# A change to a kernel

A Trainium2 kernel in raw Bass. Each change is traced through the code before it is run; then its result is given, and at the end why.

## The inputs

From the reference program:

~~~python
kernel_name = 'mk_gnn_preln_d4_gnn_r32_1f10a5'
~~~

The reference program's inputs, by name, type and shape:

~~~text
x: float32 [3125, 32]
src: int32 [53125]
dst: int32 [53125]
edge_attr_16: float32 [53125, 16]
edge_type_20: int32 [53125]
L0_gnn_V1: float32 [8, 32, 32]
L0_gnn_a1: float32 [20, 8]
L0_gnn_loop1: float32 [32, 32]
L0_gnn_b1: float32 [32]
L0_gnn_V2: float32 [8, 32, 32]
L0_gnn_a2: float32 [20, 8]
L0_gnn_loop2: float32 [32, 32]
L0_gnn_b2: float32 [32]
L2_gnn_W1f: float32 [80, 64]
L2_gnn_b1f: float32 [64]
L2_gnn_W2f: float32 [64, 32]
L2_gnn_b2f: float32 [32]
L2_gnn_W1b: float32 [80, 64]
L2_gnn_b1b: float32 [64]
L2_gnn_W2b: float32 [64, 32]
L2_gnn_b2b: float32 [32]
L2_gnn_W1n: float32 [64, 64]
L2_gnn_b1n: float32 [64]
L2_gnn_W2n: float32 [64, 32]
L2_gnn_b2n: float32 [32]
L3_gnn_Wq: float32 [32, 32]
L3_gnn_Wk: float32 [32, 32]
L3_gnn_Wv: float32 [32, 32]
L3_gnn_Wo: float32 [32, 32]
~~~

## The kernel

This version passes the check below. Parts that the changes do not touch are left out, as marked.

~~~python
from contextlib import ExitStack
import concourse.bass as bass
from concourse import mybir
ALU = mybir.AluOpType
ACT = mybir.ActivationFunctionType
F32 = mybir.dt.float32
BF16 = mybir.dt.bfloat16
F16 = mybir.dt.float16
I32 = mybir.dt.int32
U32 = mybir.dt.uint32
AX_X = mybir.AxisListType.X
P = 128
N = 3125
# ... lines 14 to 16 left out
F = 32
FE = 16
HID = 64
HEADS, DH = 4, 8
LN_EPS = 1e-5
NB = (N + P - 1) // P
NP_ = NB * P
LAST = N - (NB - 1) * P
EP = P
EC = (E + P - 1) // P
FULL = EC - 1
REST = E - P * FULL
G = 8
BUFS = 5
T = ((E - NB) // P + NB + BUFS * G - 1) // (BUFS * G) * (BUFS * G)
# ... lines 32 to 38 stand in the diff
class Steps:
    def __init__(self, eng, sem, base=0):
        self.eng, self.sem, self.base, self.count = eng, sem, base, 0
    def done(self, instruction):
        instruction.then_inc(self.sem, 1)
        self.count += 1
        self.eng.wait_ge(self.sem, self.base + self.count)
def pipeline(eng, rounds, step, lag):
    for i in range(rounds):
        for k in range(BUFS):
            step(i, k)
    for k in range(lag):
# ... lines 51 to 57 left out
def load_aligned(eng, unused, regs, table, first):
    before = first % 4
    eng.load(unused[0:before] + regs, table[:, first - before:first + len(regs)])
# ... lines 61 to 68 left out
def build(nc, a, out):
    ctx = ExitStack()
    def sb(stack, name, shape, dt=F32):
        return stack.enter_context(nc.sbuf_tensor(name, shape, dt))
    def ps(stack, name, shape, dt=F32):
        return stack.enter_context(nc.psum_tensor(name, shape, dt))
    taken = []
    def sem(stack, name):
        taken.append(stack.enter_context(nc.semaphore(name)))
        return taken[-1]
    def clear_semaphores():
        with nc.Block() as block:
            @block.gpsimd
            def _(pool):
                numbers = sorted(x.num for x in taken)
                first = numbers[0]
                for n, following in zip(numbers, numbers[1:] + [None]):
                    if following != n + 1:
                        pool.sem_clear(range(first, n + 1))
                        first = following
        taken.clear()
    with ctx:
# ... lines 91 to 98 left out
        s = {
            "ident": sb(ctx, "ident", [P, P]),
# ... lines 101 to 111 left out
            "dcol": sb(ctx, "dst_columns", [1, 2, T], I32),
            "last_tile": sb(ctx, "last_tiles", [1, NB], I32),
# ... lines 114 to 118 left out
            "end": sb(ctx, "block_ends", [P, T]),
# ... lines 120 to 124 left out
        with ExitStack() as with_records:
            s["rec"] = sb(with_records, "records", [P, T, REC])
            with ExitStack() as first:
                s["idx_msg"] = sb(first, "message_indices", [P, T], U32)
                s["w_term"] = sb(first, "w_rel_term", [F, R, F])
                second = relation_weights(a, s, sb, sem, first, 2)
# ... lines 131 to 133 left out
            with ExitStack() as st:
                front, parts = flow_front(nc, a, s, sb, sem, st)
                sum_layer(nc, a, s, d, sb, ps, sem, parts)
                flow_layer(nc, a, s, d, sb, ps, sem, front)
        clear_semaphores()
        attention_layer(nc, a, s, d, out, sb, ps, sem)
def nodes_in(sp, tile, dram, signal):
    sp.dma_start(tile[:, 0:(NB - 1) * F].rearrange("p (b f) -> p b f", f=F),
                 dram[0:(NB - 1) * P, :].rearrange("(b p) f -> p b f", p=P)).then_inc(signal, 16)
    sp.dma_start(tile[0:LAST, (NB - 1) * F:NB * F], dram[(NB - 1) * P:N, :]).then_inc(signal, 16)
def sort_edges(nc, a, s, d, sb, ps, sem, second):
    with ExitStack() as st:
        stage = sb(st, "stage", [EP, EC, REC])
        dst = sb(st, "dst_in", [EP, EC], I32)
        src = sb(st, "src_in", [EP, EC], I32)
        typ = s["dstl"][:].bitcast(I32)[:, 0:EC]
        row = sb(st, "sorted_row", [EP, EC], U32)
# ... lines 151 to 153 left out
        with ExitStack() as st2:
# ... lines 155 to 157 left out
            tmp, tmp2 = (s[n][:].bitcast(I32)[:, 0:EC] for n in ("end", "keep"))
# ... lines 159 to 162 left out
            toti = sb(st2, "total_counts_int", [EP, NB], I32)
# ... lines 164 to 183 left out
            with nc.Block() as block:
                @block.sync
                def _(sp):
# ... lines 187 to 203 left out
                    sp.dma_start(d["sorted"][0:T * P, :].rearrange("(p t) w -> p (t w)", p=P),
                                 s["rec"][:].rearrange("p t w -> p (t w)")).then_inc(pads, 16)
# ... lines 206 to 208 left out
                def _(pool):
                    pool.memset(s["ident"][:], 0.0).then_inc(consts, 1)
# ... lines 211 to 222 left out
                    for m in (s["ident"], s["identb"]):
# ... lines 224 to 227 left out
                    pool.memset(s["rec"][:], 0.0).then_inc(recs, 1)
                    pool.wait_ge(recs, 1)
                    pool.memset(s["rec"][:, :, DSTL:DSTL + 1], -1.0).then_inc(recs, 1)
                @block.scalar
                def _(act):
                    act.wait_ge(staged, 96)
                    act.copy(stage[:, :, SRC], src[:]).then_inc(records_staged, 1)
                    act.copy(stage[:, :, TYPE], typ[:]).then_inc(records_staged, 1)
                @block.vector
                def _(dve):
# ... lines 238 to 274 left out
                    dve.tensor_scalar(past, tno, uptoc[:, 0:1], None, ALU.is_ge).then_inc(tmap, 1)
# ... lines 276 to 301 left out
                def _(pe):
# ... lines 303 to 305 left out
                    pe.matmul(pcnt[:, NB:2 * NB], below[0:EP, :], cnt[:], start=False, stop=True,
                              skip_group_check=True).then_inc(counts_ready, 1)
# ... lines 308 to 313 left out
        with ExitStack() as st2:
            sent = s["moved"]["sort"]
            front = table_stage(nc, a, s, d, sb, ps, sem, st2, 1, W, w_ready)
# ... lines 317 to 343 left out
def block_limits(s, sb, ps, sem, st):
    dblk = sb(st, "tile_blocks", [1, T])
    edge = sb(st, "block_edges", [1, 2 * T])
    po = [ps(st, f"p_limits{i}", [P, BANK]) for i in range(2)]
    vs, ready, rep = (sem(st, f"limits_{n}") for n in ("steps", "ready", "replicated"))
# ... lines 349 to 357 left out
        dve.tensor_copy(s["end"][:], po[1][:, 0:T])
        dve.tensor_scalar(s["keep"][:], s["begin"][:], 0.0, None, ALU.is_equal)
        dve.tensor_copy(s["anyt"][:], po[0][:, T:T + NB])
    def pe_part(pe):
        pe.wait_ge(ready, 1)
        pe.matmul(po[0][:, 0:T], s["ones"][0:1, :], edge[:, 0:T], start=True, stop=True)
        pe.matmul(po[0][:, T:T + NB], s["ones"][0:1, :], s["any_tile"][:], start=False, stop=True,
                  skip_group_check=True)
        pe.matmul(po[1][:, 0:T], s["ones"][0:1, :], edge[:, T:2 * T], start=True, stop=True).then_inc(rep, 1)
    return {"dve": dve_part, "pe": pe_part}
PARTS = 4
PT_ = T // PARTS
assert PT_ * PARTS == T and PT_ % 11 == 0
def edge_indices(s, d, sb, sem, st):
    f = sb(st, "index_scratch", [P, T])
    back = [sem(st, f"records_back{c}") for c in range(PARTS)]
    vs, ready = (sem(st, f"index_{n}") for n in ("steps", "ready"))
    def sp_part(sp):
        rows = d["sorted"][0:T * P, :].rearrange("(p t) w -> p t w", p=P)
        for c in range(PARTS):
            sl = slice(c * PT_, (c + 1) * PT_)
            sp.dma_start(s["rec"][:, sl, :].rearrange("p t w -> p (t w)"), rows[:, sl, :].rearrange("p t w -> p (t w)"))\
                .then_inc(back[c], 16)
    def dve_part(dve):
        v = Steps(dve, vs)
        for c in range(PARTS):
            sl = slice(c * PT_, (c + 1) * PT_)
            dve.wait_ge(back[c], 16)
            v.done(dve.tensor_scalar(f[:, sl], s["rec"][:, sl, SRC], float(R), None, ALU.mult))
            dve.tensor_tensor(s["idx_msg"][:, sl], f[:, sl], s["rec"][:, sl, TYPE], ALU.add).then_inc(ready, 1)
# ... lines 388 to 393 left out
def norm_vector(dve, s, v, ln_var, ln_std):
# ... lines 395 to 402 left out
    dve.tensor_scalar(stat[:, 1, :], stat[:, 0, :], 1.0 / F, LN_EPS, ALU.mult, ALU.add).then_inc(ln_var, 1)
    dve.wait_ge(ln_std, 1)
    v.done(dve.reciprocal(stat[:, 3, :], stat[:, 2, :]))
    v.done(dve.scalar_tensor_tensor(out=h3, in0=c3, scalar=0.0, in1=bc(3), op0=ALU.max, op1=ALU.mult))
def norm_scalar(act, s, ln_var, ln_std):
    act.wait_ge(ln_var, 1)
    act.activation(s["stat"][:, 2, :], s["stat"][:, 1, :], ACT.Sqrt).then_inc(ln_std, 1)
def transpose_nodes(pe, s, pt, h_ready, turned, taken):
    pe.wait_ge(h_ready, 1)
    for c in range((NB + 3) // 4):
        if c >= 2:
            pe.wait_ge(taken, c - 1)
# ... lines 415 to 417 left out
        last.then_inc(turned, 1)
def copy_transposed(eng, copy, s, pt, turned, taken):
    for c in range((NB + 3) // 4):
        n = min(4 * P, NP_ - 4 * P * c)
        eng.wait_ge(turned, c + 1)
        copy(s["hT"][0:F, 4 * P * c:4 * P * c + n], pt[c % 2][0:F, 0:n]).then_inc(taken, 1)
TURNS = (NB + 3) // 4
def relation_weights(a, s, sb, sem, st, layer):
    V = sb(st, f"basis{layer}", [F, NBASIS, F])
    coef = sb(st, f"coef{layer}", [F, R * NBASIS])
    W = sb(st, f"w_rel{layer}", [F, R, F])
    Wt = s["w_term"]
    w_in, wstep, w_ready = (sem(st, f"{n}{layer}") for n in ("w_in", "wsteps", "w_ready"))
    def load(sp):
        sp.dma_start(V[:], a[f"L0_gnn_V{layer}"].rearrange("b i o -> i b o")).then_inc(w_in, 16)
        sp.dma_start(coef[:], a[f"L0_gnn_a{layer}"].rearrange("(z r) b -> z (r b)", z=1)
                     .to_broadcast([F, R * NBASIS])).then_inc(w_in, 16)
    def make(eng):
        w = Steps(eng, wstep)
        eng.wait_ge(w_in, 32)
# ... lines 438 to 447 left out
def table_stage(nc, a, s, d, sb, ps, sem, st, layer, W, w_ready):
# ... lines 449 to 451 left out
    py = [[ps(st, f"p_message{layer}{i}{j}", [P, BANK]) for j in range(2)] for i in range(2)]
    x_in, x_zeroed = (sem(st, f"{n}{layer}") for n in ("x_in", "x_zeroed"))
    h_ready, vs, ln_var, ln_std = (sem(st, f"{n}{layer}") for n in ("h_ready", "vsteps", "ln_var", "ln_std"))
    turned, taken, made = (sem(st, f"{n}{layer}") for n in ("turned", "taken", "messages_made"))
# ... lines 456 to 468 left out
    def dve_part(dve, beside=lambda b: None):
# ... lines 470 to 475 left out
        dve.sem_inc(h_ready, 1)
# ... lines 477 to 483 left out
    def act_part(act, beside=lambda b: None):
        if layer == 1:
            norm_scalar(act, s, ln_var, ln_std)
        for b in range(NB):
# ... lines 488 to 490 left out
            act.copy(y[b % 2][:, half:2 * half], py[b % 2][1][:, 0:half]).then_inc(got[1], 1)
            beside(b)
    def pe_part(pe):
        transpose_nodes(pe, s, pt, h_ready, turned, taken)
        pe.wait_ge(taken, TURNS)
# ... lines 496 to 512 left out
CHUNKS = (T + P - 1) // P
FIFTHS = 5
def edge_rows(s, d, sb, sem, st, pt):
    srcf = sb(st, "source_centred", [P, T])
    typf = sb(st, "type_float", [P, T])
    turned = [sb(st, f"{n}_turned", [P, CHUNKS, P], F16) for n in ("src", "type")]
    ready, done, copied, out = (sem(st, f"edge_rows_{n}") for n in ("ready", "done", "copied", "out"))
    def dve_part(dve):
        dve.tensor_scalar(srcf[:], s["rec"][:, :, SRC], float(-MIDDLE), None, ALU.add).then_inc(ready, 1)
        dve.tensor_copy(typf[:], s["rec"][:, :, TYPE]).then_inc(ready, 1)
# ... lines 523 to 536 left out
    def sp_part(sp):
        full = T // P
        for i, n in enumerate(("src_rows", "type_rows")):
            sp.wait_ge(copied, i + 1)
            sp.dma_start(d[n][0:full * P, :].rearrange("(c p) e -> p c e", p=P),
                         turned[i][:, 0:full, :]).then_inc(out, 16)
            sp.dma_start(d[n][full * P:T, :], turned[i][0:T - full * P, full, :]).then_inc(out, 16)
        sp.wait_ge(out, 64)
    return {"dve": dve_part, "pe": pe_part, "sp": sp_part}
def add_up_pass(nc, a, s, d, sb, ps, sem, k, init, finish):
    name = f"rel{k}"
    with ExitStack() as st:
        acc = ps(st, f"{name}_acc", [P, 2 * BANK])
        parts = init(st, acc)
        with ExitStack() as st1:
# ... lines 552 to 579 left out
            with nc.Block() as block:
# ... lines 581 to 692 left out
                def _(act):
                    for g in range(RGROUPS):
# ... lines 695 to 697 left out
                        act.copy(gT[g % 2][:], pp[g % 2][0:3 * F, 0:RW]).then_inc(pick_taken, 1)
# ... lines 699 to 704 left out
                def _(pe):
# ... lines 706 to 710 left out
                    def add(g, t, rhs):
# ... lines 712 to 766 left out
def clear_acc(pe, s, zeros, banks):
    for bank in banks:
        pe.matmul(bank, s["identb"][0:1, :], zeros[0:1, :].bitcast(BF16)[:, 0:BANK], start=True, stop=True,
                  skip_group_check=True)
def relational_layers(nc, a, s, d, sb, ps, sem, second):
# ... lines 772 to 787 left out
    def after_first(st, acc):
        with ExitStack() as st2:
            front = table_stage(nc, a, s, d, sb, ps, sem, st2, 2, W, w_ready)
            with nc.Block() as block:
                @block.vector
                def _(dve):
# ... lines 794 to 796 left out
                    front["dve"](dve)
                block.sync(front["sp"])
                block.scalar(front["act"])
                block.tensor(front["pe"])
# ... lines 801 to 805 left out
def residual_norm(nc, s, d, sb, ps, sem, tag, acc):
    with ExitStack() as st:
        vs, ln_var, ln_std, h_ready, h_out = (sem(st, f"{n}_{tag}") for n in
                                              ("res_steps", "ln_var", "ln_std", "h_ready", "h_out"))
        with nc.Block() as block:
            @block.vector
            def _(dve):
                v = Steps(dve, vs)
                v.done(dve.tensor_tensor(s["x"][:], acc[:, 0:NB * F], s["x"][:], ALU.add))
                norm_vector(dve, s, v, ln_var, ln_std)
                dve.sem_inc(h_ready, 1)
            @block.scalar
            def _(act):
                norm_scalar(act, s, ln_var, ln_std)
            @block.sync
            def _(sp):
                sp.wait_ge(h_ready, 1)
                sp.dma_start(d["nodes"].rearrange("(b p) f -> p b f", p=P),
                             s["h"][:].rearrange("p (b f) -> p b f", f=F)).then_inc(h_out, 16)
                sp.wait_ge(h_out, 16)
def sum_layer(nc, a, s, d, sb, ps, sem, more):
# ... lines 827 to 829 left out
    GT = G - PT
    with ExitStack() as st:
        zeros = sb(st, "sum_zeros", [1, BANK])
# ... lines 833 to 835 left out
        zeroed, vs = (sem(st, f"sum_{n}") for n in ("zeroed", "steps"))
        with ExitStack() as st2:
# ... lines 838 to 842 left out
            turned = [sb(st2, f"sum_picked_turned{b}", [3 * F, PT * P], BF16) for b in range(2)]
# ... lines 844 to 853 left out
            with nc.Block() as block:
# ... lines 855 to 877 left out
                def _(dve):
                    v = Steps(dve, vs)
                    dve.memset(zeros[:], 0.0).then_inc(zeroed, 1)
# ... lines 881 to 886 left out
                    def onehots(out, first, n):
                        return dve.tensor_tensor(out, lanes[:].unsqueeze(1).to_broadcast([P, n, P]),
                                                 s["dstl"][:, first:first + n].unsqueeze(2).to_broadcast([P, n, P]),
                                                 ALU.is_equal)
                    def sources(g, lo, hi):
                        for c in range(lo, hi):
# ... lines 893 to 895 left out
                    for g in range(rounds * bufs):
# ... lines 897 to 900 left out
                        for n in range(FIFTHS):
# ... lines 902 to 904 left out
                            if n < FIFTHS - 2:
                                lo, hi = (x * GT // (FIFTHS - 2) for x in (n, n + 1))
                                onehots(hot[b][:, lo:hi, :], g * G + lo, hi - lo)
# ... lines 908 to 912 left out
                def _(act):
                    for g in range(rounds * bufs):
# ... lines 915 to 917 left out
                        act.copy(turned[g % 2][:], pp[g % 2][0:3 * F, 0:PT * P]).then_inc(pick_taken, 1)
# ... lines 919 to 921 left out
                        act.copy(picked[g % 2][:], pt[:, 0:PT * 3 * F]).then_inc(turn_taken, 1)
                @block.tensor
                def _(pe):
                    pe.wait_ge(zeroed, 2)
                    clear_acc(pe, s, zeros, [acc[:, 0:BANK], acc[:, BANK:2 * BANK]])
                    regs = [[pe.alloc_register(f"sum_col{i}{t}") for t in range(G)] for i in range(3)]
                    unused = [pe.alloc_register(f"sum_unused{i}") for i in range(3)]
                    def add(g, t, hot, rhs):
                        col = pe.snap(regs[g % 3][t], min_val=0, max_val=(NB - 1) * F)
                        for x in rhs:
                            last = pe.matmul(acc[:, bass.ds(col, F)], hot, x, start=False, stop=True,
                                             skip_group_check=True)
# ... lines 934 to 943 left out
                    def gathered_rows(g):
# ... lines 945 to 947 left out
                        for t in range(GT):
                            last = add(g, t, hot[b][:, t, :], [rows[b][:, t, :]])
                        last.then_inc(rows_used, 1)
                    def turn(g):
                        pe.wait_ge(pick_taken, g + 1)
                        if g >= 1:
                            pe.wait_ge(turn_taken, g)
                        for t in range(PT):
                            last = pe.transpose(pt[:, t * 3 * F:(t + 1) * 3 * F], turned[g % 2][:, t * P:(t + 1) * P],
                                                s["identb"][0:3 * F, 0:3 * F])
                        last.then_inc(turn_done, 1)
                    def picked_rows(g):
                        pe.wait_ge(hot_ready, g + 1)
                        pe.wait_ge(turn_taken, g + 1)
                        for t in range(PT):
                            last = add(g, GT + t, hotb[g % bufs][:, t, :],
# ... lines 964 to 967 left out
                    for g in range(groups):
                        if g + 1 < groups:
                            pick(g + 1)
                        turn(g)
                        if g >= 1:
                            picked_rows(g - 1)
                        if g == groups - 1:
                            picked_rows(g)
                        gathered_rows(g)
            residual_norm(nc, s, d, sb, ps, sem, "b", acc)
def to_row(ap):
    return ap.rearrange("(z f) -> z f", z=1)
XW = 2 * F + FE + 1
def flow_front(nc, a, s, sb, sem, st):
    f = {
# ... lines 983 to 1000 stand in the diff
        w1f, w1b = a["L2_gnn_W1f"], a["L2_gnn_W1b"]
        for rows, frm, bwd in ((0, F, 0), (F, 0, F)):
            sp.dma_start(W1[rows:rows + F, 0:HID], w1f[frm:frm + F, :]).then_inc(w_in, 16)
            sp.dma_start(W1[rows:rows + F, HID:2 * HID], w1b[bwd:bwd + F, :]).then_inc(w_in, 16)
        sp.dma_start(W1[2 * F:2 * F + FE, 0:HID], w1f[2 * F:2 * F + FE, :]).then_inc(w_in, 16)
        sp.dma_start(W1[2 * F:2 * F + FE, HID:2 * HID], w1b[2 * F:2 * F + FE, :]).then_inc(w_in, 16)
        sp.dma_start(W1[XW - 1:XW, 0:HID], to_row(a["L2_gnn_b1f"])).then_inc(w_in, 16)
# ... lines 1008 to 1037 stand in the diff
                  allow_small_or_imprecise_dtypes=True).then_inc(const, 1)
    return f, {"sp": sp_part, "dve": dve_part, "pool": pool_part}
def flow_layer(nc, a, s, d, sb, ps, sem, front):
    G = 4
# ... lines 1042 to 1049 stand in the diff
        with ExitStack() as st2:
            hot = [sb(st2, f"flow_onehot{b}", [P, G, P], BF16) for b in range(BUFS)]
            X = [sb(st2, f"flow_x{b}", [P, G, XW]) for b in range(BUFS)]
            OT = sb(st2, "flow_onehot_turned", [P, G, P], BF16)
            hs = sb(st2, "flow_h_stack", [P, NB, 3, F], BF16)
            XT = sb(st2, "flow_x_turned", [XW, G * P])
            H = sb(st2, "flow_hidden", [2 * HID, G * P])
            M = [sb(st2, f"flow_messages{b}", [P, 3, G, 2 * F]) for b in range(BUFS)]
            S = [sb(st2, f"flow_by_q{b}", [P, G, 3, 4 * F], BF16) for b in range(BUFS)]
            J = [sb(st2, f"flow_onehot_j{b}", [P, G, QJ], BF16) for b in range(BUFS)]
            pOT = ps(st2, "p_onehot_turned", [P, 2 * BANK], BF16)
            pXT = ps(st2, "p_x_turned", [P, BANK])
            pH = ps(st2, "p_hidden", [P, BANK])
            pQ = ps(st2, "p_dst_rows", [P, BANK])
            (h_parts, vs, hot_ready, used, ot_done, ot_copied, q_done, q_copied, ea_copied, xt_done,
             xt_copied, h_done, hid_ready, m_done, ms, msg_ready, m_taken) = (
                sem(st2, f"flow_{n}") for n in
                ("h_parts", "steps", "hot_ready", "used", "ot_done", "ot_copied", "q_done",
                 "q_copied", "ea_copied", "xt_done", "xt_copied", "h_done", "hid_ready", "m_done", "mstep",
                 "msg_ready", "m_taken"))
            gathered = s["moved"]["flow"]
            with nc.Block() as block:
# ... lines 1072 to 1082 left out
                def _(dve):
                    v = Steps(dve, vs)
# ... lines 1085 to 1096 left out
                    def source_onehot(g, b, t):
                        dve.tensor_scalar(J[b][:, t, :], iotaj[:], srcj[:, bass.ds(g * G + t, 1)], None, ALU.is_equal)
                    def destinations(i, g, b):
                        dve.wait_ge(xt_done, g + 1)
                        dve.wait_ge(q_done, g + 1)
                        dve.tensor_reduce(X[b][:, :, F:2 * F], pQ[:, 0:3 * G * F]
                                          .rearrange("p (t k f) -> p t f k", k=3, f=F), AX_X, ALU.add)\
                            .then_inc(q_copied, 1)
                    def messages(i, g, b):
                        dve.wait_ge(m_done, g + 1)
                        dve.tensor_tensor(M[b][:, 0], pH[:, 0:2 * G * F].rearrange("p (t f) -> p t f", f=2 * F),
                                          b2[:].unsqueeze(1).to_broadcast([P, G, 2 * F]), ALU.add).then_inc(m_taken, 1)
# ... lines 1109 to 1120 left out
                        for k in range(3):
                            if k == 2:
                                dve.wait_ge(ms, g * MS + MS)
                            last = dve.tensor_tensor(
                                S[b][:, :, k, :].rearrange("p t (q f) -> p t q f", q=4),
                                top(M[b][:, k])[:, :, F:2 * F].unsqueeze(2).to_broadcast([P, G, 4, F]),
                                qm[:, bass.ds(g * G, G), :].unsqueeze(3).to_broadcast([P, G, 4, F]), ALU.mult)
# ... lines 1128 to 1135 left out
                def _(act):
                    def edges(i, g, b):
                        act.wait_ge(xt_done, g + 1)
                        act.copy(X[b][:, :, 2 * F:XW], s["rec"][:, bass.ds(g * G, G), 0:FE + 1]).then_inc(ea_copied, 1)
                    def onehots(i, g, b):
                        act.wait_ge(ot_done, g + 1)
                        act.copy(OT[:].rearrange("p t e -> p (t e)"), pOT[:, 0:G * P]).then_inc(ot_copied, 1)
                    def hidden(i, g, b):
                        act.wait_ge(h_done, g + 1)
                        act.activation(H[:], pH[:], ACT.Relu).then_inc(hid_ready, 1)
                    def inputs(i, g, b):
                        act.wait_ge(xt_done, g + 1 + BUFS)
                        act.copy(XT[:], pXT[0:XW, :]).then_inc(xt_copied, 1)
                    def step(i, k):
                        stage(onehots, i, k, 0)
                        stage(hidden, i, k, 1)
# ... lines 1152 to 1155 left out
                def _(pe):
# ... lines 1157 to 1172 left out
                    def turn_inputs(i, g, b):
# ... lines 1174 to 1176 left out
                        for t in range(G):
                            last = pe.transpose(pXT[0:XW, t * P:(t + 1) * P], X[b][:, t, :], s["ident"][:])
                        last.then_inc(xt_done, 1)
                    def first_products(i, g, b):
                        pe.wait_ge(xt_copied, g + 1)
                        pe.wait_ge(m_taken, g + 1)
                        pe.matmul(pH[:], W1[:], XT[:], start=True, stop=True).then_inc(h_done, 1)
                    def second_products(i, g, b):
                        pe.wait_ge(hid_ready, g + 1)
                        for t in range(G):
                            last = pe.matmul(pH[:, 2 * t * F:2 * (t + 1) * F], H[:, t * P:(t + 1) * P], W2[:],
                                             start=True, stop=True)
                        last.then_inc(m_done, 1)
                    def add_up(i, g, b, products):
                        if products[0] == 0:
                            pe.wait_ge(msg_ready, g + 1)
                        for n in products:
                            t, k = divmod(n, 3)
                            pe.matmul(accF[:, bass.ds(cols[b, t], F)], hot[b][:, t, :], top(M[b][:])[:, k, t, 0:F],
                                      start=False, stop=True, skip_group_check=True)
                            for lo, hi in ((0, BANK), (BANK, QJ)):
                                last = pe.matmul(accB[:, lo:hi], S[b][:, t, k, :],
                                                 J[b][:, t, lo:hi], start=False, stop=True, skip_group_check=True)
# ... lines 1200 to 1202 left out
                    pe.sem_inc(used, BUFS)
                    pe.sem_inc(xt_done, BUFS)
                    pe.sem_inc(m_taken, 1)
                    clear_acc(pe, s, zeros, [x[:, i * BANK:(i + 1) * BANK] for x in (accF, accB) for i in range(2)])
                    def step(i, k):
                        stage(turn_onehots, i, k, 0)
                        stage(first_products, i, k, 1)
                        stage(add_up, i, k, 3, (0, 1, 2))
                        stage(second_products, i, k, 1)
                        stage(pick_destinations, i, k, 0)
                        stage(add_up, i, k, 3, (3, 4, 5, 6, 7, 8, 9))
                        stage(turn_inputs, i, k, 0)
# ... lines 1215 to 1252 stand in the diff
                        act.activation(HT[0:HID, 4 * P * c:4 * P * c + n], po[0:HID, (c % 2) * BANK:(c % 2) * BANK + n],
                                       ACT.Relu, bias=bn1[:, 0:1]).then_inc(h_ready, 1)
                    norm_scalar(act, s, ln_var, ln_std)
                @block.gpsimd
                def _(pool):
# ... lines 1258 to 1287 stand in the diff
                        last = pe.matmul(po[:, b * F:(b + 1) * F], HT[:, b * P:(b + 1) * P], Wn2[:],
                                         start=True, stop=True)
                    last.then_inc(o_done, 1)
def attention_layer(nc, a, s, d, out, sb, ps, sem):
    with ExitStack() as st:
        q = sb(st, "att_q_parts", [P, 3, NB * F])
        Wo = sb(st, "att_wo", [F, F])
        tmax = sb(st, "tile_max", [P, T, HEADS])
        O = sb(st, "tile_sums", [P, T, OW])
        pick = sb(st, "att_pick", [3 * G * HEADS, G, P], BF16)
        only = sb(st, "att_head_rows", [3 * G * HEADS, HEADS])
        negb = sb(st, "att_mask_bias", [P, 1])
        w_in = sem(st, "att_weights_in")
        with ExitStack() as st2:
# ... lines 1302 to 1307 left out
            turned, taken, q_done, q_taken, kv_out, kv_taken, h_ready, pre = (
                sem(st2, f"att_{n}") for n in
                ("turned", "taken", "qkv_done", "q_taken", "kv_out", "kv_taken", "h_ready", "prepared"))
            with nc.Block() as block:
# ... lines 1312 to 1326 left out
                def _(sp):
                    for i, n in enumerate(("Wq", "Wk", "Wv")):
                        sp.dma_start(Wp[:, i * F:(i + 1) * F], a[f"L3_gnn_{n}"]).then_inc(w_in, 16)
                    sp.dma_start(Wo[:], a["L3_gnn_Wo"]).then_inc(w_in, 16)
                    sp.wait_ge(kv_taken, TURNS)
# ... lines 1332 to 1335 left out
                def _(dve):
                    dve.sem_inc(h_ready, 1)
                    copy_transposed(dve, dve.tensor_copy, s, pt, turned, taken)
                    for c in range(TURNS):
# ... lines 1340 to 1344 left out
                        dve.tensor_scalar(q[:, 0, 4 * F * c:4 * F * c + F * n].rearrange("p (b f) -> p b f", b=n),
                                          pp[c % 2][:, 0:3 * F * n].rearrange("p (b f) -> p b f", b=n)[:, :, 0:F],
                                          float(DH) ** -0.5, None, ALU.mult).then_inc(q_taken, 1)
                    dve.wait_ge(q_taken, TURNS)
# ... lines 1349 to 1351 left out
                    dve.tensor_reduce(only[:], heads[:], AX_X, ALU.add)
                @block.tensor
                def _(pe):
                    transpose_nodes(pe, s, pt, h_ready, turned, taken)
                    pe.wait_ge(taken, TURNS)
                    pe.wait_ge(w_in, 64)
                    for c in range(TURNS):
# ... lines 1359 to 1365 left out
        with ExitStack() as st2:
# ... lines 1367 to 1384 left out
            (indexed, hot_ready, go, ot_done, ot_copied, q_done, vs, parts_ready, parts_turned, parts_copied,
             score_done, max_ready, rows_done, gap_ready, e_ready, msg_ready, o_done, o_copied, max_kept, go_pe,
             tparts_ready, mparts_ready, ts, mst, row_ready) = (
                sem(st2, f"attp_{n}") for n in
                ("indexed", "hot_ready", "waits", "ot_done", "ot_copied", "q_done", "steps", "parts_ready",
                 "parts_turned", "parts_copied", "score_done", "max_ready", "rows_done", "gap_ready", "e_ready",
                 "msg_ready", "o_done", "o_copied", "max_kept", "tensor_waits",
# ... lines 1392 to 1394 left out
            with nc.Block() as block:
# ... lines 1396 to 1407 left out
                def _(dve):
# ... lines 1409 to 1411 left out
                    def onehots(i, g, b):
                        dve.wait_ge(o_done, g + 1)
# ... lines 1414 to 1417 left out
                    def scores(i, g, b):
                        v = Steps(dve, vs, g * VS)
                        dve.wait_ge(gathered[b], i * (16 * G) + 16 * G)
                        dve.wait_ge(q_done, g + 1)
                        v.done(dve.tensor_tensor(prod[:], pQ[:, 0:G * F].rearrange("p (t f) -> p t f", f=F),
                                                 KV[b][:, :, 0:F], ALU.mult))
                        v.done(dve.tensor_reduce(sc[b][:, 0].rearrange("p t h -> p (t h)"),
                                                 prod[:].rearrange("p t (h e) -> p (t h) e", e=DH), AX_X, ALU.add))
# ... lines 1426 to 1437 left out
                    def gaps(i, g, b):
                        dve.wait_ge(rows_done, g + 1)
                        dve.tensor_reduce(rowmax[:], pO[:, 0:3 * G * HEADS]
                                          .rearrange("p (t k h) -> p t h k", k=3, h=HEADS), AX_X, ALU.add)\
# ... lines 1442 to 1444 left out
                    def messages(i, g, b):
                        dve.wait_ge(e_ready, g + 1)
                        v = Steps(dve, mst, g * 2)
                        v.done(dve.tensor_tensor(msg[b][:, 0, :, 0:F].rearrange("p t (h e) -> p t h e", e=DH),
                                                 KV[b][:, :, F:2 * F].rearrange("p t (h e) -> p t h e", e=DH),
                                                 msg[b][:, 0, :, F:OW].unsqueeze(3).to_broadcast([P, G, HEADS, DH]),
                                                 ALU.mult))
# ... lines 1452 to 1463 left out
                def _(act):
                    def masks(i, g, b):
                        act.wait_ge(ot_done, g + 1)
                        flat = lambda x: x[:].rearrange("p t e -> p (t e)")
                        act.copy(flat(OT[b]), pOT[:]).then_inc(ot_copied, 1)
# ... lines 1469 to 1479 left out
                    def keep_maxima(i, g, b):
                        act.wait_ge(max_ready, g * G + G + PR)
                        act.copy(tmax[:, bass.ds(g * G, G), :], tm[b][:, 0]).then_inc(max_kept, 1)
                    def keep_sums(i, g, b):
                        act.wait_ge(o_done, g + 1 + BUFS)
# ... lines 1485 to 1495 left out
                def _(pe):
# ... lines 1497 to 1535 left out
                    def add_up(i, g, b):
# ... lines 1537 to 1541 left out
                        last.then_inc(o_done, 1)
                    pe.sem_inc(o_done, BUFS)
# ... lines 1544 to 1559 left out
        with ExitStack() as st2:
            begin, end, keep, anyt = (s[n] for n in ("begin", "end", "keep", "anyt"))
# ... lines 1562 to 1569 left out
            po = ps(st2, "p_att_out", [P, 2 * BANK])
            vs, gap, wexp, att_ready, turned, taken, o_done, x_ready, x_out = (
                sem(st2, f"join_{n}") for n in ("steps", "gap_ready", "exp_ready",
# ... lines 1573 to 1575 left out
            with nc.Block() as block:
                @block.vector
                def _(dve):
# ... lines 1579 to 1610 left out
                    for c in range(TURNS):
                        n = min(4, NB - 4 * c) * P
                        dve.wait_ge(turned, c + 1)
                        dve.tensor_copy(aT[:, 4 * P * c:4 * P * c + n], pt[c % 2][0:F, 0:n]).then_inc(taken, 1)
                    dve.wait_ge(o_done, 1)
                    dve.tensor_tensor(s["x"][:], po[:, 0:NB * F], s["x"][:], ALU.add).then_inc(x_ready, 1)
# ... lines 1617 to 1621 left out
                def _(pe):
                    def outputs(c):
                        pe.wait_ge(taken, c + 1)
# ... lines 1625 to 1629 left out
                    for c in range(TURNS):
                        if c >= 2:
                            pe.wait_ge(taken, c - 1)
# ... lines 1633 to 1635 left out
                        last.then_inc(turned, 1)
                        if c >= 1:
                            outputs(c - 1)
                    outputs(TURNS - 1).then_inc(o_done, 1)
                @block.sync
                def _(sp):
                    sp.wait_ge(x_ready, 1)
                    sp.dma_start(out[0:(NB - 1) * P, :].rearrange("(b p) f -> p b f", p=P),
                                 s["x"][:, 0:(NB - 1) * F].rearrange("p (b f) -> p b f", f=F)).then_inc(x_out, 16)
                    sp.dma_start(out[(NB - 1) * P:N, :], s["x"][0:LAST, (NB - 1) * F:NB * F]).then_inc(x_out, 16)
# ... lines 1646 to 1658 left out
        array = np.ascontiguousarray(inputs[name])
# ... lines 1660 to 1664 left out
~~~

## The check

Each version is built for the chip and then run in the instruction-level simulator with its race detector on. The run must end, and the outputs must be finite and agree with the reference within bounds. A version can fail by a data race, a semaphore race, a deadlock, NaN or inf, wrong values, a read of memory that it has not written, or a refusal by the build. The simulator fills memory that was never written with NaN and refuses most reads of bytes that still belong to an earlier tile. The race detector takes semaphore waits and drains, with what follows from them, as order. Queue order serves between TensorE's matmuls and transposes, except in the row-tile case below; on another engine it does not order a compute instruction's write after an earlier compute instruction's read, whatever the distance. It also counts as data races, when nothing orders them, two engines on one PSUM bank and 32-partition quadrant, reads included; two matmuls from different row tiles of one tiling mode into one bank and quadrant; and two Pool instructions in which different Q7 cores both read or both write the same 16 partitions, the cores being counted from each operand's start partition. A wait on an engine's compute instruction covers its earlier compute instructions. Most reads of SBUF or PSUM bytes last written under another tensor's name are refused, padding included.

## Change 1, to the kernel above

~~~diff
--- before.py
+++ after.py
@@ -32,7 +32,7 @@
 ROUNDS = T // G // BUFS
 ONE, DSTL, SRC, TYPE, REC = FE, FE + 1, FE + 2, FE + 3, FE + 4
 SB = 4
-QJ = (NB // 4) * P + LAST
+QJ = (N + 3) // 4
 NEG = -1.0e30
 OW = F + HEADS
 BANK = 512
@@ -983,18 +983,17 @@
         "W1": sb(st, "flow_w1", [XW, 2 * HID]),
         "W2": sb(st, "flow_w2", [2 * HID, 2 * F]),
         "b2": sb(st, "flow_b2", [P, 2 * F]),
-        "Wn1": sb(st, "node_w1", [2 * F, HID]),
+        "Wn1": sb(st, "node_w1", [F, HID]),
+        "Wn1b": sb(st, "node_w1_backward", [P, 4, HID]),
         "bn1": sb(st, "node_b1", [HID, 1]),
         "Wn2": sb(st, "node_w2", [HID + 1, F]),
-        "total": sb(st, "flow_total", [P, NB, 2 * F]),
+        "total": sb(st, "flow_total", [P, NB, F]),
         "zeros": sb(st, "flow_zeros", [1, BANK]),
         "iotaj": sb(st, "iota_j", [P, QJ], F16),
         "srcj": sb(st, "source_j", [P, T]),
         "qm": sb(st, "source_q_mask", [P, T, 4], BF16),
     }
-    si = sb(st, "source_int", [P, T], I32)
-    si2 = sb(st, "source_int2", [P, T], I32)
-    sf = sb(st, "source_q", [P, T])
+    sf = [sb(st, f"source_q{i}", [P, T]) for i in range(3)]
     w_in, w_zero, steps, const = (sem(st, f"flow_{n}") for n in ("weights_in", "w2_zeroed", "front_steps", "iota_made"))
     def sp_part(sp):
         W1, W2, b2 = f["W1"], f["W2"], f["b2"]
@@ -1008,30 +1007,31 @@
         sp.dma_start(W1[XW - 1:XW, HID:2 * HID], to_row(a["L2_gnn_b1b"])).then_inc(w_in, 16)
         sp.dma_start(b2[:, 0:F], to_row(a["L2_gnn_b2f"]).to_broadcast([P, F])).then_inc(w_in, 16)
         sp.dma_start(b2[:, F:2 * F], to_row(a["L2_gnn_b2b"]).to_broadcast([P, F])).then_inc(w_in, 16)
-        sp.dma_start(f["Wn1"][:], a["L2_gnn_W1n"]).then_inc(w_in, 16)
+        sp.wait_ge(w_zero, 2)
+        sp.dma_start(f["Wn1"][:], a["L2_gnn_W1n"][0:F, :]).then_inc(w_in, 16)
+        for q in range(4):
+            sp.dma_start(f["Wn1b"][q * F:(q + 1) * F, q, :], a["L2_gnn_W1n"][F:2 * F, :]).then_inc(w_in, 16)
         sp.dma_start(f["bn1"][:], a["L2_gnn_b1n"].rearrange("(p z) -> p z", z=1)).then_inc(w_in, 16)
         sp.dma_start(f["Wn2"][0:HID, :], a["L2_gnn_W2n"]).then_inc(w_in, 16)
         sp.dma_start(f["Wn2"][HID:HID + 1, :], to_row(a["L2_gnn_b2n"])).then_inc(w_in, 16)
-        sp.wait_ge(w_zero, 1)
         sp.dma_start(W2[0:HID, 0:F], a["L2_gnn_W2f"]).then_inc(w_in, 16)
         sp.dma_start(W2[HID:2 * HID, F:2 * F], a["L2_gnn_W2b"]).then_inc(w_in, 16)
-        sp.wait_ge(w_in, 16 * 16)
+        sp.wait_ge(w_in, 16 * 20)
     def dve_part(dve):
         v = Steps(dve, steps)
         dve.memset(f["W2"][:], 0.0).then_inc(w_zero, 1)
+        dve.memset(f["Wn1b"][:], 0.0).then_inc(w_zero, 1)
         v.done(dve.memset(f["zeros"][:], 0.0))
         v.done(dve.memset(f["total"][:], 0.0))
-        v.done(dve.tensor_copy(si[:], s["rec"][:, :, SRC]))
-        v.done(dve.tensor_scalar(si2[:], si[:], 9, 7, ALU.arith_shift_right, ALU.logical_shift_left))
-        v.done(dve.tensor_copy(sf[:], si2[:]))
-        v.done(dve.tensor_scalar(si2[:], si[:], P - 1, None, ALU.bitwise_and))
-        v.done(dve.tensor_copy(f["srcj"][:], si2[:]))
-        v.done(dve.tensor_tensor(f["srcj"][:], f["srcj"][:], sf[:], ALU.add))
-        v.done(dve.tensor_scalar(si2[:], si[:], 7, None, ALU.arith_shift_right))
-        v.done(dve.tensor_scalar(si2[:], si2[:], 3, None, ALU.bitwise_and))
-        v.done(dve.tensor_copy(sf[:], si2[:]))
+        source = s["rec"][:, :, SRC]
+        v.done(dve.tensor_scalar(sf[0][:], source, float(QJ), None, ALU.is_ge))
+        for i in (1, 2):
+            v.done(dve.scalar_tensor_tensor(out=sf[i][:], in0=source, scalar=float((i + 1) * QJ), in1=sf[i - 1][:],
+                                            op0=ALU.is_ge, op1=ALU.add))
+        dve.scalar_tensor_tensor(out=f["srcj"][:], in0=sf[2][:], scalar=float(-QJ), in1=source,
+                                 op0=ALU.mult, op1=ALU.add)
         for q in range(4):
-            dve.scalar_tensor_tensor(out=f["qm"][:, :, q], in0=sf[:], scalar=float(q), in1=s["rec"][:, :, ONE],
+            dve.scalar_tensor_tensor(out=f["qm"][:, :, q], in0=sf[2][:], scalar=float(q), in1=s["rec"][:, :, ONE],
                                      op0=ALU.is_equal, op1=ALU.mult)
     def pool_part(pool):
         pool.iota(f["iotaj"][:], pattern=[[1, QJ]], base=0, channel_multiplier=0,
@@ -1042,8 +1042,8 @@
     rounds = T // G // BUFS
     stage = stages(rounds)
     with ExitStack() as st:
-        W1, W2, b2, Wn1, bn1, Wn2, total, zeros, iotaj, srcj, qm = (
-            front[n] for n in ("W1", "W2", "b2", "Wn1", "bn1", "Wn2", "total", "zeros", "iotaj", "srcj", "qm"))
+        W1, W2, b2, Wn1, Wn1b, bn1, Wn2, total, zeros, iotaj, srcj, qm = (
+            front[n] for n in ("W1", "W2", "b2", "Wn1", "Wn1b", "bn1", "Wn2", "total", "zeros", "iotaj", "srcj", "qm"))
         back = sb(st, "backward_sums", [P, QJ])
         accF = ps(st, "flow_acc_fwd", [P, 2 * BANK])
         accB = ps(st, "flow_acc_bwd", [P, 2 * BANK])
@@ -1215,38 +1215,32 @@
                         stage(add_up, i, k, 3, (10, 11))
                     pipeline(pe, rounds, step, 3)
         with ExitStack() as st2:
-            FT = [sb(st2, f"flow_total_turned{i}", [2 * F, 4 * P]) for i in range(2)]
+            FT = [sb(st2, f"flow_total_turned{i}", [F, 4 * P]) for i in range(2)]
             HT = sb(st2, "node_hidden", [HID + 1, TURNS * 4 * P])
             px = [ps(st2, f"p_node{i}", [P, BANK]) for i in range(2)]
             po = ps(st2, "p_node_out", [P, 2 * BANK])
-            vs, b_ready, b_turned, b_taken, t_turned, t_taken, h_done, h_ready, o_done, ln_var, ln_std, x_ready, h_out = (
-                sem(st2, f"node_{n}") for n in ("steps", "back_ready", "back_turned", "back_taken", "turned", "taken",
+            vs, b_ready, f_ready, t_turned, t_taken, h_done, h_ready, o_done, ln_var, ln_std, x_ready, h_out = (
+                sem(st2, f"node_{n}") for n in ("steps", "back_ready", "forward_ready", "turned", "taken",
                                                 "hidden_done", "hidden_ready", "out_done", "ln_var", "ln_std",
                                                 "x_ready", "h_out"))
             with nc.Block() as block:
                 @block.vector
                 def _(dve):
                     v = Steps(dve, vs)
-                    dve.tensor_copy(back[:], accB[:, 0:QJ]).then_inc(b_ready, 1)
-                    v.done(dve.tensor_copy(total[:, :, 0:F], accF[:, 0:NB * F].rearrange("p (b f) -> p b f", f=F)))
-                    for c in range(TURNS):
-                        n = P if c < TURNS - 1 else LAST
-                        q = min(4, NB - 4 * c)
-                        dve.wait_ge(b_turned, c + 1)
-                        dve.tensor_copy(total[0:n, 4 * c:4 * c + q, F:2 * F],
-                                        px[c % 2][0:n, 0:q * F].rearrange("p (b f) -> p b f", f=F)).then_inc(b_taken, 1)
+                    dve.tensor_copy(total[:], accF[:, 0:NB * F].rearrange("p (b f) -> p b f", f=F)).then_inc(f_ready, 1)
                     for c in range(TURNS):
                         n = min(4, NB - 4 * c) * P
                         dve.wait_ge(t_turned, c + 1)
                         if c >= 2:
                             dve.wait_ge(h_done, c - 1)
-                        dve.tensor_copy(FT[c % 2][:, 0:n], px[c % 2][0:2 * F, 0:n]).then_inc(t_taken, 1)
+                        dve.tensor_copy(FT[c % 2][:, 0:n], px[c % 2][0:F, 0:n]).then_inc(t_taken, 1)
                     dve.wait_ge(o_done, 1)
                     v.done(dve.scalar_tensor_tensor(out=s["x"][:], in0=po[:, 0:NB * F], scalar=0.0, in1=s["x"][:],
                                                     op0=ALU.max, op1=ALU.add))
                     norm_vector(dve, s, v, ln_var, ln_std)
                 @block.scalar
                 def _(act):
+                    act.copy(back[:], accB[:, 0:QJ]).then_inc(b_ready, 1)
                     for c in range(TURNS):
                         n = min(4, NB - 4 * c) * P
                         act.wait_ge(h_done, c + 1)
@@ -1258,30 +1252,36 @@
                     pool.memset(HT[HID:HID + 1, :], 1.0).then_inc(x_ready, 1)
                 @block.tensor
                 def _(pe):
-                    pe.wait_ge(b_ready, 1)
-                    for c in range(TURNS):
-                        n = P if c < TURNS - 1 else LAST
-                        if c >= 2:
-                            pe.wait_ge(b_taken, c - 1)
-                        pe.transpose(px[c % 2][0:n, 0:P], back[:, c * P:c * P + n], s["ident"][:]).then_inc(b_turned, 1)
-                    pe.wait_ge(b_taken, TURNS)
+                    pe.wait_ge(f_ready, 1)
                     def turn(c):
                         if c >= 2:
                             pe.wait_ge(t_taken, c - 1)
                         for b in range(4 * c, min(4 * c + 4, NB)):
-                            last = pe.transpose(px[c % 2][0:2 * F, (b % 4) * P:(b % 4 + 1) * P], total[:, b, :],
+                            last = pe.transpose(px[c % 2][0:F, (b % 4) * P:(b % 4 + 1) * P], total[:, b, :],
                                                 s["ident"][:])
                         last.then_inc(t_turned, 1)
-                    turn(0)
-                    for c in range(TURNS):
-                        if c + 1 < TURNS:
-                            turn(c + 1)
+                    def hidden(c):
+                        lo = 4 * P * c
                         n = min(4, NB - 4 * c) * P
+                        bank = po[0:HID, (c % 2) * BANK:(c % 2) * BANK + n]
                         pe.wait_ge(t_taken, c + 1)
                         if c >= 2:
                             pe.wait_ge(h_ready, c - 1)
-                        pe.matmul(po[0:HID, (c % 2) * BANK:(c % 2) * BANK + n], Wn1[:], FT[c % 2][:, 0:n],
-                                  start=True, stop=True).then_inc(h_done, 1)
+                        last = pe.matmul(bank, Wn1[:], FT[c % 2][:, 0:n], start=True, stop=True)
+                        for q in range(4):
+                            first, end = max(lo, q * QJ), min(lo + n, (q + 1) * QJ)
+                            if first < end:
+                                last = pe.matmul(bank[:, first - lo:end - lo], Wn1b[:, q, :],
+                                                 back[:, first - q * QJ:end - q * QJ],
+                                                 start=False, stop=True, skip_group_check=True)
+                        last.then_inc(h_done, 1)
+                    turn(0)
+                    turn(1)
+                    pe.wait_ge(b_ready, 1)
+                    for c in range(TURNS):
+                        hidden(c)
+                        if c + 2 < TURNS:
+                            turn(c + 2)
                     pe.wait_ge(h_ready, TURNS)
                     pe.wait_ge(x_ready, 1)
                     for b in range(NB):
~~~

### Trace

**Step 1. The hunks.**
- Line 35: `QJ` goes from 6·128+53 = 821 to (3125+3)//4 = 782; it sizes `iotaj`, `J`, `back` and the `accB` columns.
- Allocations: `Wn1` becomes [32,64], new `Wn1b` [128,4,64], `total` [128,25,32]; `si`, `si2`, `sf` become three fp32 `sf[i]`.
- `sp_part`: `w_zero` wait moved up and raised to 2, `Wn1` load split, four `Wn1b` DMAs, `w_in` target 320.
- `dve_part`: `Wn1b` memset; `srcj` and `qm` recomputed by compares.
- `flow_layer`: `Wn1b` unpacked.
- Node block: `FT` [32,512]; `b_turned`, `b_taken` removed, `f_ready` added; the `back` copy moves to ACT.
- PE: `back` transposes removed, `hidden(c)` accumulates into `po`, new order of `turn`.

**Step 2. The source split.** `sf[2]` = (src≥782)+(src≥1564)+(src≥2346) = q, and `srcj` = src − 782q. src=781 gives (0,781); 782 gives (1,0); 3124 gives (3,778). All lie below 782 and are exact in fp16 `iotaj` (integers to 2048). `add_up` writes `accB[:, 0:512]` and `accB[:, 512:782]`, 270 columns in the second bank. `S` is laid out "(q f)", so `accB[q·32+f, j]` is feature f of node 782q+j. `qm` is multiplied by `rec[:, :, ONE]`; pad records are memset to 0, so they add nothing.

**Step 3. DVE neighbours in `dve_part`.** Each `sf[i]` write is wrapped in `v.done`, so `sf[i-1]` is complete before it is read, and `sf[2]` before `srcj` and `qm` read it. The `srcj` write has no wait. Does a neighbour touch `srcj`? The four `qm` ops write `qm[:, :, q]` and read `sf[2]` and `rec`: no overlap. Its reader `source_onehot` sits in a later `nc.Block`; `qm` ended the part unwaited in the same way and crosses the same boundary. All tensor operands are SBUF from partition 0, with immediate scalars. How `more` is woven into `sum_layer` is left out.

**Step 4. `w_zero` and `w_in`.** The two memsets each add 1, and SP waits for 2, the final value, so no other pair of increments meets it. Both `W2` DMAs and the four `Wn1b` DMAs follow that wait, which closes the write-after-write on the zeros. The `Wn1b` DMAs write partitions 32q..32q+31, slot q: disjoint, partitions from dim 0. Count: `W1` 4+2+2 = 8, `b2` 2, `Wn1` 1, `Wn1b` 4, `bn1` 1, `Wn2` 2, `W2` 2, total 20, and 16·20 = 320 matches. The old count was 16, as in the old constant. SBUF grows by 1 KiB per partition for `Wn1b` and `total` shrinks by 3200 bytes; the three `sf` replace three tensors of equal size.

**Step 5. PSUM evacuation.** DVE reads `accF`, ACT reads `accB`; each is its own two-bank tensor. The Trainium skill, "PSUM — Partial Sum Buffer", counts reads by two engines on one bank and quadrant as a collision, and these banks differ. `back` is written whole, 128×782, under its own name; `pe.wait_ge(b_ready, 1)` stands before `hidden(0)`. `total[:]` is written whole, and `pe.wait_ge(f_ready, 1)` precedes `turn(0)`. `clear_acc` wrote both banks of both accumulators. Banks in use: 2+2+2+2 = 8, unchanged.

**Step 6. Waits removed.** `b_ready` at the head of PE is replaced as in step 5. `b_taken` ≥ 7 guarded `px` reuse after the `back` transposes and covered the `total` writes; the first use is gone and `f_ready` covers the second. `b_turned` had only the removed DVE loop as reader.

**Step 7. Rotation, TURNS = 7.** PE order: turn0, turn1, hidden0, turn2, hidden1, turn3, …, hidden4, turn6, hidden5, hidden6.
- turn(2) overwrites `px[0]` after `t_taken` ≥ 1, the DVE copy c=0. turn(6) needs ≥ 5, copy 4, also `px[0]`.
- DVE copy 2 needs `t_turned` ≥ 3 and `h_done` ≥ 1; turn2 and hidden0 need only copy 0. Copy 6 needs `t_turned` 7 and `h_done` 5, from turn6 and hidden4.
- `h_done` is on the last matmul of `hidden(c)`, covering the earlier read of `FT[c%2]`.
- hidden(c) needs `t_taken` ≥ c+1 and, from c=2, `h_ready` ≥ c−1, the ACT read of the same `po` bank. While PE writes bank c%2, ACT can only be on chunk c−1, the other bank, since chunk c needs `h_done` c+1.
- DVE reads `px[c%2]` while PE may write turn(c+1), the other bank; turn(c+2) waits for that copy.
- ACT's `back` copy waits on nothing in the block, so `b_ready` always arrives.

No cycle forms. For c=6, n=128, turn6 writes `px[0][0:32, 0:128]` and DVE reads the same.

**Step 8. Ranges in `hidden`.** Boundaries: 0, 782, 1564, 2346, 3128.
- c=0: q0, `bank[0:512]`, `back[0:512]`.
- c=1 (512..1024): q0 `bank[0:270]`, `back[512:782]`; q1 `bank[270:512]`, `back[0:242]`.
- c=3 (1536..2048): q1 `bank[0:28]`, `back[754:782]`; q2 `bank[28:512]`, `back[0:484]`.
- c=4 (2048..2560): q2 `back[484:782]`, 298 columns; q3 `bank[298:512]`, `back[0:214]`.
- c=6 (3072..3200): q3 up to 3128, `bank[0:56]`, `back[726:782]`. Columns 779..781 are pad nodes and hold zeros; nodes 3128..3199 get only the forward term.

All within bounds, and each node gets one backward term.

**Step 9. Accumulation and values.** The `start=True` matmul clears the bits of its bank on quadrants 0–1, then sets them on columns 0..n of 64 partitions; the `start=False` matmuls hit subsets of those and add. `Wn1b[:, q, :]` is zero outside partitions 32q..32q+31, so it selects group q of `back` times rows 32..63 of `W1n`; `Wn1` holds rows 0..31 for the forward sums, the old `total` order. The other groups are finite sums times zero. `stop=True` on the first matmul followed by `start=False, skip_group_check=True` is the form `block_limits` uses, and the same PSUM page says the last flag has no effect.

**Step 10. Row tiles into one bank?** The first matmul has K=32 (`Wn1` [32,64], `FT` [32,n], partition 0), the following ones K=128, all into one bank with no semaphore. Are these different row tiles of one tiling mode? The check's rule needs both. The K=128 matmul spans all rows and is a different mode from a 32-row tile; both operands start at partition 0, which the Trainium skill, "TensorE: Matmul & The Clock Gate", names as fixing the row position, and it states that matmuls start and end in program order. All four `Wn1b` slices start at partition 0 because the selection is by zeros, not by partition slices. Queue order holds. All operands are fp32, M=64, N≤512. The `turn` transposes take [128,32] in and give [32,128] out.

**Step 11. Weighing.** No certain fault appeared. The riskiest new access is the K=128 accumulation onto the K=32 result in `po`, closed by the shared row position 0 of `Wn1b[:, q, :]` and by `pe.wait_ge(b_ready, 1)` for `back`. Lesser risks are the unwaited `srcj` write and left-out lines that may depend on the old `QJ` mapping. The version is expected to pass.

Verdict before the run: it passes the check (chance of passing: 82 in 100).

### Result

The version passed the check. It also gave the right result on a Trainium2 chip.

## Why change 1 passed

A near version failed with a data race:

~~~text
PsumBankConflict: PSUM bank conflict (core 0): PE WRITE(p_node_out) and the earlier PE WRITE(p_node_out) both use PSUM bank 7, partitions 0-31, and nothing orders them: the earlier instruction is PE instruction #11827 and engine PE is only synchronized with PE instructions through #11819. PSUM collision: two Tensor Engine matmuls from different row tiles (stationary operands at SBUF partitions 0 and 32, tiling mode 32x64) write the same PSUM bank quadrant (partitions 0-63 and 0-63) without ordering. The PE array runs different row tiles of one tiling mode concurrently; on trn2 this is NRT error 1004 (PSUM_COLLISION) at 4 or more fp32 columns per matmul and silently wrong sums at 1-2 columns. [cut]
~~~

From that version to this one:

~~~diff
--- before.py
+++ after.py
@@ -985,5 +985,5 @@
         "b2": sb(st, "flow_b2", [P, 2 * F]),
         "Wn1": sb(st, "node_w1", [F, HID]),
-        "Wn1b": sb(st, "node_w1_backward", [P, HID]),
+        "Wn1b": sb(st, "node_w1_backward", [P, 4, HID]),
         "bn1": sb(st, "node_b1", [HID, 1]),
         "Wn2": sb(st, "node_w2", [HID + 1, F]),
@@ -1008,11 +1008,11 @@
         sp.dma_start(b2[:, 0:F], to_row(a["L2_gnn_b2f"]).to_broadcast([P, F])).then_inc(w_in, 16)
         sp.dma_start(b2[:, F:2 * F], to_row(a["L2_gnn_b2b"]).to_broadcast([P, F])).then_inc(w_in, 16)
+        sp.wait_ge(w_zero, 2)
         sp.dma_start(f["Wn1"][:], a["L2_gnn_W1n"][0:F, :]).then_inc(w_in, 16)
         for q in range(4):
-            sp.dma_start(f["Wn1b"][q * F:(q + 1) * F, :], a["L2_gnn_W1n"][F:2 * F, :]).then_inc(w_in, 16)
+            sp.dma_start(f["Wn1b"][q * F:(q + 1) * F, q, :], a["L2_gnn_W1n"][F:2 * F, :]).then_inc(w_in, 16)
         sp.dma_start(f["bn1"][:], a["L2_gnn_b1n"].rearrange("(p z) -> p z", z=1)).then_inc(w_in, 16)
         sp.dma_start(f["Wn2"][0:HID, :], a["L2_gnn_W2n"]).then_inc(w_in, 16)
         sp.dma_start(f["Wn2"][HID:HID + 1, :], to_row(a["L2_gnn_b2n"])).then_inc(w_in, 16)
-        sp.wait_ge(w_zero, 1)
         sp.dma_start(W2[0:HID, 0:F], a["L2_gnn_W2f"]).then_inc(w_in, 16)
         sp.dma_start(W2[HID:2 * HID, F:2 * F], a["L2_gnn_W2b"]).then_inc(w_in, 16)
@@ -1021,4 +1021,5 @@
         v = Steps(dve, steps)
         dve.memset(f["W2"][:], 0.0).then_inc(w_zero, 1)
+        dve.memset(f["Wn1b"][:], 0.0).then_inc(w_zero, 1)
         v.done(dve.memset(f["zeros"][:], 0.0))
         v.done(dve.memset(f["total"][:], 0.0))
@@ -1271,8 +1272,7 @@
                             first, end = max(lo, q * QJ), min(lo + n, (q + 1) * QJ)
                             if first < end:
-                                last = pe.matmul(bank[:, first - lo:end - lo], Wn1b[q * F:(q + 1) * F, :],
-                                                 back[q * F:(q + 1) * F, first - q * QJ:end - q * QJ],
-                                                 start=False, stop=True, skip_group_check=True,
-                                                 tile_position=(q * F, 0))
+                                last = pe.matmul(bank[:, first - lo:end - lo], Wn1b[:, q, :],
+                                                 back[:, first - q * QJ:end - q * QJ],
+                                                 start=False, stop=True, skip_group_check=True)
                         last.then_inc(h_done, 1)
                     turn(0)
~~~

The exposed place is `hidden(c)`, where up to three matmuls write one bank of `po` with no semaphore between them. By the check's rule and the Trainium skill, "PSUM — Partial Sum Buffer", queue order does not serve two matmuls from different row tiles of one tiling mode into one bank and quadrant, even on disjoint columns.

The near version took group q by slicing, `Wn1b[q * F:(q + 1) * F, :]` with `tile_position=(q * F, 0)`. The message names stationary operands at partitions 0 and 32, mode 32x64, output partitions 0-63 of `p_node_out`. Partition 32 is q=1, first issued at c=1, nodes 782..1023. The partition-0 matmul is likely q=0 of that chunk or the `Wn1[:]` matmul; the message does not say which. The older `po` matmuls `Wn1[:]` and `Wn2[:]` all start at partition 0, one row tile.

This version issues `Wn1b[:, q, :]` against `back[:, first - q * QJ:end - q * QJ]`: 128 rows from partition 0 for every q, so no second row tile exists. The selection comes from zeros: `dve.memset(f["Wn1b"][:], 0.0)`, ordered before the four DMAs by `sp.wait_ge(w_zero, 2)`. The result reports right values on the chip as well.

The trace in hindsight. The forecast was right. Step 10 decided it: every `Wn1b[:, q, :]` starts at partition 0, which is what the near version lacked. Steps 4 and 9 secured the zeros and the accumulation.

Step 3 rested on left-out lines: the weaving of `more` into `sum_layer`. Step 2 assumed that left-out parts of `add_up` and `messages` do not depend on the old `QJ` mapping. The clean race check and the right values settle both for this run.

To carry over. When a change adds matmuls that write one PSUM bank and quadrant with only queue order between them, list the start partition and row count of each stationary operand: 32-row slices at different starts are different row tiles and, in one tiling mode, collide. A full 128-row operand from partition 0 that selects by zeros avoids this, provided its memset is waited on before the DMAs that fill it.
